# A change to a kernel

A Trainium2 kernel in raw Bass. Each change is traced through the code before it is run; then its result is given, and at the end why.

## The inputs

From the reference program:

~~~python
kernel_name = 'mk_gnn_resnorm_d1_gnn_r32_c02805'
_drawn_inputs = setup_inputs
def setup_inputs(seed: int=0):
    np.random.seed(seed)
    _w = jnp.asarray
    def _rec_inputs():
        import jax
        import jax.numpy as jnp
        _gk = jax.random.key(seed)
        x = -0.0005121 + 1.001 * jax.random.normal(jax.random.fold_in(_gk, 1), (50000, 64), jnp.float32)
        src = jax.random.randint(jax.random.fold_in(_gk, 2), (50000,), 0, 50000, jnp.int32)
        dst = jnp.minimum((50000 * jax.random.uniform(jax.random.fold_in(_gk, 3), (50000,)) ** 2.0).astype(jnp.int32), 49999)
        _o = jnp.argsort(dst, stable=True)
        src = src[_o]
        dst = dst[_o]
        edge_attr_64 = 0.000189758 + 1.00013 * jax.random.normal(jax.random.fold_in(_gk, 11), (50000, 64), jnp.float32)
        return (x, src, dst, edge_attr_64)
    x, src, dst, edge_attr_64 = _rec_inputs()
    def _L0_gnn_setup():
        import jax, jax.numpy as jnp
        import numpy as np
        N = 50000
        E = 25000
        D_IN = 64
        D_HID = 128
        EPS = 1e-07
        LN_EPS = 1e-05
        def _layer_norm(h, g, b):
            mu = jnp.mean(h, axis=-1, keepdims=True)
            var = jnp.mean((h - mu) ** 2, axis=-1, keepdims=True)
            return (h - mu) * jax.lax.rsqrt(var + LN_EPS) * g + b
        key = jax.random.key(seed)
        ks = jax.random.split(key, 10)
        x = jax.random.normal(ks[0], (N, D_IN), dtype=jnp.float32)
        edge_index = jax.random.randint(ks[1], (2, E), 0, N, dtype=jnp.int32)
        edge_attr = jax.random.normal(ks[2], (E, D_IN), dtype=jnp.float32)
        s1 = 1.0 / np.sqrt(D_IN)
        s2 = 1.0 / np.sqrt(D_HID)
        W1 = jax.random.uniform(ks[3], (D_HID, D_IN), jnp.float32, -s1, s1)
        b1 = jax.random.uniform(ks[4], (D_HID,), jnp.float32, -s1, s1)
        g1 = jnp.ones((D_HID,), jnp.float32)
        be1 = jnp.zeros((D_HID,), jnp.float32)
        W2 = jax.random.uniform(ks[5], (D_IN, D_HID), jnp.float32, -s2, s2)
        b2 = jax.random.uniform(ks[6], (D_IN,), jnp.float32, -s2, s2)
        return {'x': x, 'edge_index': edge_index, 'edge_attr': edge_attr, 'W1': W1, 'b1': b1, 'g1': g1, 'be1': be1, 'W2': W2, 'b2': b2}
    _L0_gnn_all = _L0_gnn_setup()
    _L0_gnn_in = {k: v for k, v in _L0_gnn_all.items() if k in ('W1', 'b1', 'g1', 'be1', 'W2', 'b2')}
    del _L0_gnn_all
    return {'x': x, 'src': src, 'dst': dst, 'edge_attr_64': edge_attr_64, 'L0_gnn_W1': _L0_gnn_in['W1'], 'L0_gnn_b1': _L0_gnn_in['b1'], 'L0_gnn_g1': _L0_gnn_in['g1'], 'L0_gnn_be1': _L0_gnn_in['be1'], 'L0_gnn_W2': _L0_gnn_in['W2'], 'L0_gnn_b2': _L0_gnn_in['b2']}
def setup_inputs(seed=0):
    import zlib
    import numpy as np
    out = dict(_drawn_inputs(seed))
    spreads = {'L0_gnn_g1': (1.0, 0.2), 'L0_gnn_be1': (0.0, 0.1)}
    factors = {}
    for name, (base, spread) in spreads.items():
        noise = np.random.default_rng([zlib.crc32(name.encode()), seed]).standard_normal(out[name].shape)
        drawn = base * np.exp(spread * noise) if base else spread * noise
        out[name] = jnp.asarray(drawn.astype(out[name].dtype))
    for name, factor in factors.items():
        out[name] = (out[name] * factor).astype(out[name].dtype)
    return out
~~~

## The kernel

This version passes the check below. Parts that the changes do not touch are left out, as marked.

~~~python
from contextlib import ExitStack
import concourse.bass as bass
from concourse import mybir
P = 128
C = 64
G = 4
GROUP = P * G
EPS = 1e-07
LN_EPS = 1e-05
NEVER = 1e30
ALU = mybir.AluOpType
ACT = mybir.ActivationFunctionType
F32 = mybir.dt.float32
BF16 = mybir.dt.bfloat16
I32 = mybir.dt.int32
AX_X = mybir.AxisListType.X
class Step:
    def __init__(self, turn, place, ring):
        self.turn = turn + place // ring
        self.slot = place % ring
        self.j = self.turn * ring + self.slot
        self.known = isinstance(turn, int)
class Slot:
    def __init__(self, turn, place, ring, steps):
        self.turn, self.place, self.ring, self.steps = turn, place, ring, steps
    def step(self, off):
        s = Step(self.turn, self.place + off, self.ring)
        if s.known and not 0 <= s.j < self.steps:
            return None
        return s
def pipeline(engine, body, steps, ring, before, after):
    lo = -(-(after + 2) // ring)
    hi = (steps - before - 1) // ring
    for i in range(-before, lo * ring):
        body(Slot(i // ring, i % ring, ring, steps))
    with engine.Fori(lo, hi) as turn:
        for place in range(ring):
            body(Slot(turn, place, ring, steps))
    for i in range(hi * ring, steps + after):
        body(Slot(i // ring, i % ring, ring, steps))
def wait(engine, sem, n):
    if isinstance(n, int) and n <= 0:
        return
    engine.wait_ge(sem, n)
def gnn_resnorm(nc, x, src, dst, edge_attr, W1, b1, g1, be1, W2, b2, out):
    N = x.shape[0]
    E = src.shape[0]
    F = W1.shape[0]
    assert x.shape[1] == C and F == P
    HALF = -(-E // (2 * GROUP)) * GROUP
    NI = HALF // GROUP
    TILES = HALF // P
    TG = TILES // 2
    NB = -(-N // GROUP)
    NC = NB * G
# ... lines 56 to 62 stand in the diff
    mask_dram = nc.dram_tensor("mask_dram", (4, HALF), BF16, kind="Internal").ap()
    seg_rows = nc.dram_tensor("seg_rows", (2 * HALF + 2, C), F32, kind="Internal").ap()
    with ExitStack() as ctx:
        def sb(name, shape, dt=F32):
            return ctx.enter_context(nc.sbuf_tensor(name, shape, dt))
        def sem(name):
            return ctx.enter_context(nc.semaphore(name))
        psum = ctx.enter_context(nc.psum_tensor("psum", [P, 8, 512], F32))
        ramp = sb("ramp", [P, P])
        ident = sb("ident", [P, P])
        minus_ident = sb("minus_ident", [P, P])
        center = sb("center", [P, P])
        mean_w = sb("mean_w", [P, P])
        ones = sb("ones", [P, P])
        before_w = sb("before_w", [P, P])
        node_ramp = sb("node_ramp", [P, P])
        col_ramp = sb("col_ramp", [P, NC])
        node_ids = sb("node_ids", [P, P], BF16)
        col_ids = sb("col_ids", [P, NC], BF16)
        raw = sb("raw", [P, 3, 4, P], I32)
        rawf = sb("rawf", [P, 3, 4, P])
        src_idx = sb("src_idx", [P, TILES, 2], I32)
        dst_f = sb("dst_f", [P, TILES, 2])
# ... lines 86 to 92 stand in the diff
        pick = sb("pick", [4, 2, P], BF16)
        mid_i = sb("mid_i", [P, 2], I32)
        mid_f = sb("mid_f", [P, 2])
        mid_cnt = sb("mid_cnt", [P, 4])
        mid_int = sb("mid_int", [P, 4], I32)
        w1_in = sb("w1_in", [P, 2, C])
        w2_in = sb("w2_in", [C, P])
        vecs = sb("vecs", [P, 3])
# ... lines 101 to 103 left out
        b2_row = sb("b2_row", [1, G, C])
        b2_rest = sb("b2_rest", [1, 2, G, C])
        b2_part = sb("b2_part", [1, 3, G, C], BF16)
# ... lines 107 to 115 stand in the diff
        e_exp = sb("e_exp", [P, 2, GROUP])
        c_exp = sb("c_exp", [P, 2, GROUP])
        e_msg = sb("e_msg", [P, 2, GROUP])
# ... lines 119 to 126 stand in the diff
        upto = sb("upto", [P, NB, G])
        block_n = sb("block_n", [P, NB])
        block_end = sb("block_end", [P, NB])
        block_0 = sb("block_0", [P, NB])
        some = sb("some", [P, NB, G])
        last_edge = sb("last_edge", [P, NB, G], I32)
# ... lines 133 to 144 left out
        z_log = sb("z_log", [P, 2, G])
        z_inv = sb("z_inv", [P, 2, G])
# ... lines 147 to 153 stand in the diff
        masks_made = sem("masks_made")
        masks_out = sem("masks_out")
        masks_here = sem("masks_here")
        idx_turned = sem("idx_turned")
        idx_made = sem("idx_made")
        w_turned = sem("w_turned")
# ... lines 160 to 170 stand in the diff
        maxed = sem("maxed")
        carried = sem("carried")
        drop_made = sem("drop_made")
        below_made = sem("below_made")
        c_made = sem("c_made")
        e_made = sem("e_made")
# ... lines 177 to 179 left out
        snapped = sem("snapped")
        log_made = sem("log_made")
        inv_made = sem("inv_made")
# ... lines 183 to 190 stand in the diff
        m_act = sem("m_act")
        merged_stored = sem("merged_stored")
        p_dve = sem("p_dve")
        p_pe = sem("p_pe")
# ... lines 195 to 216 left out
        out_stored = [sem(f"out_stored{i}") for i in range(R)]
        idx_ps = psum[:, 0:2, 0:4 * TG].rearrange("p a (g t) -> p a g t", g=4)
        w_ps = psum[:, 3, :]
        msg_ps = psum[:, 0:2, :]
        same_ps = psum[:, 2, :]
        drop_ps = psum[:, 3:5, :]
        back_ps = psum[:, 5, :]
        count_ps = psum[:, 6, 0:NC]
        small_ps = psum[:, 7, :]
# ... lines 226 to 229 left out
        def edge_rows(table, half, j):
            return table[bass.ds(j * GROUP + half * HALF, GROUP), :].rearrange("(k p) c -> p k c", p=P)
# ... lines 232 to 294 stand in the diff
            for q in range(2):
                for h in range(2):
# ... lines 297 to 299 left out
            sp.dma_start(masks[:, :], mask_dram).then_inc(masks_here, 16)
            sp.wait_ge(idx_made, 1)
# ... lines 302 to 312 stand in the diff
                        sp.dma_start(e_sum[:, s.slot, :, 0, :], edge_rows(edge_attr, 0, s.j)).then_inc(attr_here[s.slot], 16)
                        sp.dma_start(e_sum[:, s.slot, 0:full, 1, :], edge_attr[e0:e0 + full * P, :].rearrange(
                            "(k p) c -> p k c", p=P)).then_inc(attr_here[s.slot], 16)
                        sp.dma_start(e_sum[0:more, s.slot, full, 1, :], edge_attr[e0 + full * P:E, :]).then_inc(
                            attr_here[s.slot], 16)
                    else:
# ... lines 319 to 338 stand in the diff
                if s:
                    wait(sp, o_summed, s.j - 3)
                    sp.dma_start(last_slot[:, s.slot % 4, :], last_edge[:, bass.ds(s.j, 1), :].rearrange(
# ... lines 342 to 360 left out
        def _(pool):
# ... lines 362 to 372 left out
            pool.wait_ge(pads_set, 1)
            nc.gpsimd.memset(snap[:, :, :], 0.0).then_inc(zero_set, 1)
# ... lines 375 to 393 stand in the diff
                if s:
                    pool.wait_ge(last_here[s.slot], 16 * s.turn + 16)
                    wait(pool, o_summed, s.j - 3)
                    pool.sem_inc(gathers_open, 1)
                    for k in range(G):
                        nc.gpsimd.indirect_dma_start(
                            out=agg[:, s.slot % 4, k, :], out_offset=None, in_=seg_rows,
                            in_offset=bass.IndirectOffsetOnAxis(ap=last_slot[:, s.slot % 4, k:k + 1], axis=0),
# ... lines 402 to 404 left out
        def _(dve):
            v = nc.vector
            steps = [0]
            def then(ins, last=True):
                steps[0] += 1
                ins.then_inc(prep, 1)
                if last:
                    dve.wait_ge(prep, steps[0])
            dve.wait_ge(ramps_made, 6)
            then(v.memset(ones[:, :], 1.0), last=False)
# ... lines 415 to 420 stand in the diff
            then(v.tensor_copy(node_ids[:, :], node_ramp[:, :]), last=False)
            then(v.tensor_copy(col_ids[:, :], col_ramp[:, :]))
            for a in range(2):
                for h in range(2):
                    then(v.tensor_copy(pick[:, a, h * C:(h + 1) * C],
                                       ident[0:4, 2 * a + h:2 * a + h + 1].broadcast_to((4, C))), last=False)
# ... lines 427 to 437 stand in the diff
                return t[:, :, :].rearrange("p (g t) h -> p h g t", g=2)
            def idx(a):
                return idx_ps[:, a, :, :].rearrange("p (h g) t -> p h g t", h=2)
            for h in range(2):
                then(v.tensor_copy(by_tile(src_idx)[:, h], idx(0)[:, h]), last=False)
# ... lines 443 to 453 stand in the diff
            dve.wait_ge(idx_made, 1)
            then(v.tensor_tensor(mid_cnt[:, 1:2], mid_f[:, 0:1], mid_f[:, 1:2], ALU.is_equal))
# ... lines 456 to 473 left out
            then(v.tensor_tensor(b2_rest[:, 1], b2_rest[:, 0], b2_part[:, 1], ALU.subtract))
# ... lines 475 to 549 stand in the diff
            v.tensor_copy(mrg[:, 0:3], snap[:, bass.ds(turn_of, 1), :].rearrange("p a q -> p (a q)")).then_inc(m_dve, 1)
            dve.wait_ge(m_pe, 1)
            v.tensor_copy(mrg[0:C, 3:6], small_ps[0:C, 8:11]).then_inc(m_dve, 1)
# ... lines 553 to 560 left out
            v.scalar_tensor_tensor(mrg[0:C, 13:15], mrg[0:C, 4:6], mrg[0:C, 10:11], mrg[0:C, 11:13],
                                   ALU.mult, ALU.add).then_inc(m_dve, 1)
            dve.wait_ge(m_dve, 7)
# ... lines 564 to 593 stand in the diff
                    dve.wait_ge(agg_here[s.slot], 64 * s.turn + 64)
                    dve.wait_ge(x_here[s.slot], 16 * s.turn + 16)
                    wait(dve, o_turned, s.j - 1)
                    v.tensor_tensor(o_sum[:, s.slot % 2], agg[:, s.slot % 4], x_in[:, s.slot], ALU.add).then_inc(o_summed, 1)
                s = slot.step(-3)
                if s:
                    dve.wait_ge(hinv_made, s.j + 1)
                    wait(dve, y_made, s.j - 1)
                    v.scalar_tensor_tensor(h_n[:, s.slot % 2].rearrange("p r q n -> p r (q n)"), h_ps[:, s.slot % 4],
                                           b1_c[:, 0:1], inv[:, s.slot % 2], ALU.add, ALU.mult).then_inc(h_scaled, 1)
# ... lines 604 to 615 stand in the diff
                if s:
# ... lines 617 to 632 left out
        def _(pe):
            t = nc.tensor
            pe.wait_ge(consts_made, 1)
            for a in range(2):
# ... lines 637 to 642 stand in the diff
            t.transpose(w_ps[:, P:P + C], w2_in[:, :], ident[0:C, 0:C]).then_inc(w_turned, 1)
            pe.wait_ge(idx_made, 1)
            t.matmul(small_ps[:, 0:1], ones[:, :], mid_cnt[:, 0:1], start=True, stop=True).then_inc(mid_counted, 1)
            pe.wait_ge(w_made, 1)
            pe.wait_ge(masks_here, 16)
# ... lines 648 to 695 stand in the diff
            pe.wait_ge(weighed, NI)
            def nodes(slot):
# ... lines 698 to 723 left out
                if s:
                    pe.wait_ge(o_summed, s.j + 1)
                    wait(pe, o_copied, s.j)
                    for q in range(2):
                        ins = t.transpose(ot_ps[:, q * P:(q + 1) * P],
                                          o_sum[:, s.slot % 2, 2 * q:2 * q + 2, :].rearrange("p k c -> p (k c)"), ident[:, :])
                    ins.then_inc(o_turned, 1)
            pipeline(pe, nodes, NB, R, 0, 6)
        @block.scalar
# ... lines 733 to 767 stand in the diff
                    act.wait_ge(h_scaled, s.j + 1)
# ... lines 769 to 804 left out
def kernel(**inputs):
# ... lines 806 to 811 left out
    for name in _INS:
        a = _np.ascontiguousarray(inputs[name])
        arrays[f"in_{name}_dram"] = a
        args.append(nc.dram_tensor(f"in_{name}_dram", a.shape, _mybir.dt.from_np(a.dtype), kind="ExternalInput").ap())
    for i, (shape, dtype) in enumerate(_OUTS):
        dt = _mybir.dt.from_np(_np.dtype(dtype))
        args.append(nc.dram_tensor(f"out_{i}_dram", shape, dt, kind="ExternalOutput").ap())
# ... lines 819 to 822 left out
~~~

## The check

Each version is built for the chip and then run in the instruction-level simulator with its race detector on. The run must end, and the outputs must be finite and agree with the reference within bounds. A version can fail by a data race, a semaphore race, a deadlock, NaN or inf, wrong values, a read of memory that it has not written, or a refusal by the build. The simulator fills memory that was never written with NaN and refuses most reads of bytes that still belong to an earlier tile.

## Change 1, to the kernel above

~~~diff
--- before.py
+++ after.py
@@ -56,7 +56,9 @@
     assert TG <= P and NC % 2 == 0 and NC // 2 <= 256 and NC <= 512 and N < 65535
     ZERO_ROW = 2 * HALF
     SPARE_ROW = 2 * HALF + 1
+    RE = 4
     R = 8
+    EARLY = 2
     MID = HALF
     tail_nodes = (N - (NB - 1) * GROUP) // G
     assert (N - (NB - 1) * GROUP) % G == 0
@@ -86,7 +88,7 @@
         dst_i = sb("dst_i", [P, TILES, 2], I32)
         in_run = sb("in_run", [P, TILES])
         int_a = sb("int_a", [P, TILES, 2], I32)
-        dst_p = sb("dst_p", [P, TILES, 2])
+        minus_p = sb("minus_p", [P, TILES, 2])
         dst_c = sb("dst_c", [P, TILES, 2])
         same_rows = sb("same_rows", [P, 2, 4, P], BF16)
         masks = sb("masks", [4, HALF], BF16)
@@ -107,9 +109,8 @@
         ones_b = sb("ones_b", [1, P], BF16)
         eps_col = sb("eps_col", [P, 2])
         zero_row = sb("zero_row", [2, C])
-        src_slot = sb("src_slot", [P, 2, 2 * G], I32)
-        x_src = sb("x_src", [P, 2, G, 2, C])
-        e_sum = sb("e_sum", [P, 2, G, 2, C])
+        src_slot = sb("src_slot", [P, RE, G, 2], I32)
+        e_sum = sb("e_sum", [P, RE, G, 2, C])
         same_bc = sb("same_bc", [P, 2, GROUP])
         state = sb("state", [P, 2, 3, GROUP + 1])
         below = sb("below", [P, 2, GROUP])
@@ -119,8 +120,10 @@
         log_d = sb("log_d", [P, 2, GROUP])
         quot = sb("quot", [P, 2, GROUP])
         row_out = sb("row_out", [P, 2, G, 2, C])
+        off_p = sb("off_p", [P, 2 * G, P], BF16)
         hot_p = sb("hot_p", [P, 2, 2 * G, P], BF16)
         hot_c = sb("hot_c", [P, 2, 2 * G, NC], BF16)
+        one_col = sb("one_col", [P, 1])
         snap = sb("snap", [P, NI, 3])
         mrg = sb("mrg", [P, 16])
         count = sb("count", [P, NB, G])
@@ -147,7 +150,9 @@
         res = sb("res", [P, 4, G, C])
         pads_set = sem("pads_set")
         ramps_made = sem("ramps_made")
-        loaded = sem("loaded")
+        tiles_loaded = sem("tiles_loaded")
+        weights_loaded = sem("weights_loaded")
+        mask_cut = sem("mask_cut")
         zero_set = sem("zero_set")
         prep = sem("prep")
         consts_made = sem("consts_made")
@@ -160,11 +165,10 @@
         w_made = sem("w_made")
         mid_counted = sem("mid_counted")
         mid_made = sem("mid_made")
-        src_here = [sem(f"src_here{i}") for i in range(2)]
-        attr_here = [sem(f"attr_here{i}") for i in range(2)]
-        gathered = [sem(f"gathered{i}") for i in range(2)]
+        src_here = [sem(f"src_here{i}") for i in range(RE)]
+        attr_here = [sem(f"attr_here{i}") for i in range(RE)]
+        gathered = [sem(f"gathered{i}") for i in range(RE)]
         gathers_open = sem("gathers_open")
-        summed = sem("summed")
         turned = sem("turned")
         same_spread = sem("same_spread")
         same_copied = sem("same_copied")
@@ -183,8 +187,10 @@
         divided = sem("divided")
         turned_back = sem("turned_back")
         rows_made = sem("rows_made")
-        rows_stored = [sem(f"rows_stored{i}") for i in range(2)]
-        hot_made = sem("hot_made")
+        rows_stored = [sem(f"rows_stored{i}") for i in range(RE)]
+        off_made = sem("off_made")
+        hot_p_made = sem("hot_p_made")
+        hot_c_made = sem("hot_c_made")
         counted = sem("counted")
         m_dve = sem("m_dve")
         m_pe = sem("m_pe")
@@ -232,63 +238,40 @@
         def node_rows(table, j):
             return table[bass.ds(j * GROUP, GROUP), :].rearrange("(p k) c -> p k c", k=G)
         block = ctx.enter_context(nc.Block())
-        full_tiles = E // P
-        rest = E - full_tiles * P
-        groups = []
-        for g in range(4):
-            t0 = g * TG
-            n = max(0, min(TG, full_tiles - t0))
-            groups.append((t0, n, rest if 0 <= full_tiles - t0 < TG else 0))
-        n_loads = 0
-        for t0, n, r in groups:
-            n_loads += 2 * ((n > 0) + (r > 0))
-            n_loads += (1 if t0 in (0, 2 * TG) else 0) + (n > (t0 in (0, 2 * TG))) + (r > 0)
-        n_loads += 2 + 3 + 3 + G
+        full_tiles, rest = divmod(E, P)
+        whole = full_tiles // TG
+        over = full_tiles - whole * TG
+        assert whole == 3
+        def all_rows_stored(engine):
+            for i in range(RE):
+                engine.wait_ge(rows_stored[i], 32 * len(range(i, NI, RE)))
         @block.sync
         def _(sp):
+            def early(j):
+                for half in range(2):
+                    e0 = half * HALF + j * GROUP
+                    sp.dma_start(src_slot[:, j, :, half], src[e0:e0 + GROUP].rearrange("(k p) -> p k", p=P),
+                                 allow_slow_non_contiguous=True).then_inc(src_here[j], 16)
+            def tiles(a, table, shift):
+                if shift:
+                    sp.dma_start(raw[0:1, a, 0, 1:P], table[0:P - 1].rearrange("(t e) -> t e", t=1)).then_inc(tiles_loaded, 16)
+                    sp.dma_start(raw[1:TG, a, 0, :], table[P - 1:TG * P - 1].rearrange("(t e) -> t e", e=P)).then_inc(tiles_loaded, 16)
+                g0 = 1 if shift else 0
+                sp.dma_start(raw[0:TG, a, g0:whole, :], table[g0 * TG * P - shift:whole * TG * P - shift].rearrange(
+                    "(g t e) -> t g e", e=P, t=TG)).then_inc(tiles_loaded, 16)
+                e0 = whole * TG * P - shift
+                sp.dma_start(raw[0:over, a, whole, :], table[e0:e0 + over * P].rearrange(
+                    "(t e) -> t e", e=P)).then_inc(tiles_loaded, 16)
+                e0 += over * P
+                sp.dma_start(raw[over:over + 1, a, whole, 0:rest], table[e0:e0 + rest].rearrange(
+                    "(t e) -> t e", t=1)).then_inc(tiles_loaded, 16)
+            early(0)
             sp.wait_ge(pads_set, 1)
-            n = 0
-            for g, (t0, full, r) in enumerate(groups):
-                for a, table in enumerate((src, dst)):
-                    if full:
-                        sp.dma_start(raw[0:full, a, g, :], table[t0 * P:(t0 + full) * P].rearrange(
-                            "(t e) -> t e", e=P)).then_inc(loaded, 16)
-                        n += 1
-                    if r:
-                        e0 = (t0 + full) * P
-                        sp.dma_start(raw[full:full + 1, a, g, 0:r], table[e0:e0 + r].rearrange(
-                            "(t e) -> t e", t=1)).then_inc(loaded, 16)
-                        n += 1
-                first = 0
-                if t0 in (0, 2 * TG):
-                    e0 = t0 * P
-                    sp.dma_start(raw[0:1, 2, g, 1:P], dst[e0:e0 + P - 1].rearrange("(t e) -> t e", t=1)).then_inc(loaded, 16)
-                    n += 1
-                    first = 1
-                if full > first:
-                    e0 = (t0 + first) * P - 1
-                    sp.dma_start(raw[first:full, 2, g, :], dst[e0:e0 + (full - first) * P].rearrange(
-                        "(t e) -> t e", e=P)).then_inc(loaded, 16)
-                    n += 1
-                if r:
-                    e0 = (t0 + full) * P - 1
-                    sp.dma_start(raw[full:full + 1, 2, g, 0:r], dst[e0:e0 + r].rearrange(
-                        "(t e) -> t e", t=1)).then_inc(loaded, 16)
-                    n += 1
-            for c in range(2):
-                sp.dma_start(mid_i[:, c:c + 1], dst[MID - 1 + c:MID + c].rearrange("(a b) -> a b", a=1).broadcast_to((P, 1))).then_inc(loaded, 16)
-                n += 1
-            for c, v in enumerate((b1, g1, be1)):
-                sp.dma_start(vecs[:, c:c + 1], v.rearrange("(p a) -> p a", a=1)).then_inc(loaded, 16)
-                n += 1
-            sp.dma_start(w1_in[:, 0, :], W1).then_inc(loaded, 16)
-            sp.dma_start(w1_in[:, 1, :], W1).then_inc(loaded, 16)
-            sp.dma_start(w2_in[:, :], W2).then_inc(loaded, 16)
-            n += 3
-            for k in range(G):
-                sp.dma_start(b2_row[:, k, :], b2.rearrange("(a c) -> a c", a=1)).then_inc(loaded, 16)
-                n += 1
-            assert n == n_loads
+            tiles(1, dst, 0)
+            tiles(2, dst, 1)
+            tiles(0, src, 0)
+            for j in range(1, EARLY):
+                early(j)
             sp.wait_ge(zero_set, 1)
             sp.dma_start(seg_rows[ZERO_ROW:ZERO_ROW + 2, :], zero_row[:, :]).then_inc(merged_stored, 16)
             sp.wait_ge(masks_made, 2)
@@ -302,11 +285,14 @@
             def edges(slot):
                 s = slot.step(0)
                 if s:
-                    wait(sp, summed, s.j - 1)
-                    sp.dma_start(src_slot[:, s.slot, :], src_idx[:, bass.ds(s.j * G, G), :].rearrange(
-                        "p k h -> p (k h)")).then_inc(src_here[s.slot], 16)
-                    wait(sp, turned, s.j - 1)
-                    if s.known and s.j == NI - 1:
+                    wait(sp, turned, s.j - RE + 1)
+                    if s.known and s.j < EARLY:
+                        pass
+                    else:
+                        sp.dma_start(src_slot[:, s.slot, :, :], src_idx[:, bass.ds(s.j * G, G), :]).then_inc(src_here[s.slot], 16)
+                    if s.known and s.j < EARLY:
+                        pass
+                    elif s.known and s.j == NI - 1:
                         e0 = HALF + s.j * GROUP
                         full = (E - e0) // P
                         more = E - e0 - full * P
@@ -319,20 +305,13 @@
                         for half in range(2):
                             sp.dma_start(e_sum[:, s.slot, :, half, :], edge_rows(edge_attr, half, s.j)).then_inc(
                                 attr_here[s.slot], 16)
-                s = slot.step(-5)
+                s = slot.step(-7)
                 if s:
                     wait(sp, rows_made, s.j + 1)
                     for half in range(2):
-                        sp.dma_start(edge_rows(seg_rows, half, s.j), row_out[:, s.slot, :, half, :]).then_inc(
+                        sp.dma_start(edge_rows(seg_rows, half, s.j), row_out[:, s.slot % 2, :, half, :]).then_inc(
                             rows_stored[s.slot], 16)
-            pipeline(sp, edges, NI, 2, 0, 5)
-            sp.wait_ge(rows_stored[0], 32 * ((NI + 1) // 2))
-            sp.wait_ge(rows_stored[1], 32 * (NI // 2))
-            sp.wait_ge(m_dve, 9)
-            sp.wait_ge(merged_stored, 16)
-            row = sp.value_load(mid_int[0:1, 3:4], min_val=0, max_val=SPARE_ROW)
-            sp.dma_start(seg_rows[bass.ds(row, 1), :].rearrange("a c -> c a"), mrg[0:C, 15:16],
-                         allow_slow_non_contiguous=True).then_inc(merged_stored, 16)
+            pipeline(sp, edges, NI, RE, 0, 7)
             sp.wait_ge(p_dve, 10)
             def nodes(slot):
                 s = slot.step(0)
@@ -375,19 +354,18 @@
             def edges(slot):
                 s = slot.step(0)
                 if s:
-                    pool.wait_ge(src_here[s.slot], 16 * s.turn + 16)
-                    wait(pool, summed, s.j - 1)
+                    pool.wait_ge(src_here[s.slot], 16 * s.turn + (32 if s.slot < EARLY else 16))
+                    pool.wait_ge(attr_here[s.slot], 32 * s.turn + (48 if s.known and s.j == NI - 1 else 32))
                     pool.sem_inc(gathers_open, 1)
                     for k in range(G):
                         for half in range(2):
-                            n = 2 * k + half
                             nc.gpsimd.indirect_dma_start(
-                                out=x_src[:, s.slot, k, half, :], out_offset=None, in_=x,
-                                in_offset=bass.IndirectOffsetOnAxis(ap=src_slot[:, s.slot, n:n + 1], axis=0),
+                                out=e_sum[:, s.slot, k, half, :], out_offset=None, in_=x,
+                                in_offset=bass.IndirectOffsetOnAxis(ap=src_slot[:, s.slot, k, half:half + 1], axis=0),
+                                compute_op=ALU.add,
                             ).then_inc(gathered[s.slot], 16)
-            pipeline(pool, edges, NI, 2, 0, 0)
-            pool.wait_ge(rows_stored[0], 32 * ((NI + 1) // 2))
-            pool.wait_ge(rows_stored[1], 32 * (NI // 2))
+            pipeline(pool, edges, NI, RE, 0, 0)
+            all_rows_stored(pool)
             pool.wait_ge(merged_stored, 32)
             def nodes(slot):
                 s = slot.step(0)
@@ -415,6 +393,7 @@
             then(v.memset(mean_w[:, :], 1.0 / P), last=False)
             then(v.memset(eps_col[:, 0:1], EPS), last=False)
             then(v.memset(eps_col[:, 1:2], LN_EPS), last=False)
+            then(v.memset(one_col[:, :], 1.0), last=False)
             then(v.memset(state[:, 0, 0, 0:1], 0.0), last=False)
             then(v.tensor_scalar(ident[:, :], ramp[:, :], 0.0, None, ALU.is_equal), last=False)
             then(v.tensor_scalar(before_w[:, :], ramp[:, :], 0.0, None, ALU.is_gt), last=False)
@@ -427,11 +406,13 @@
             then(v.tensor_scalar(minus_ident[:, :], ident[:, :], -1.0, None, ALU.mult), last=False)
             then(v.tensor_scalar(center[:, :], ident[:, :], -1.0 / P, None, ALU.add), last=False)
             dve.wait_ge(prep, steps[0])
-            dve.wait_ge(loaded, 16 * n_loads)
+            dve.wait_ge(tiles_loaded, 176)
             v.tensor_copy(rawf[:, :, :, :], raw[:, :, :, :]).then_inc(consts_made, 1)
             dve.wait_ge(consts_made, 1)
             v.tensor_tensor(same_rows[:, 0], rawf[:, 1], rawf[:, 2], ALU.is_equal).then_inc(masks_made, 1)
             dve.wait_ge(masks_made, 1)
+            v.memset(same_rows[0:1, 0, 2, 0:1], 0.0).then_inc(mask_cut, 1)
+            dve.wait_ge(mask_cut, 1)
             v.tensor_scalar(same_rows[:, 1], same_rows[:, 0], -1.0, NEVER, ALU.add, ALU.mult).then_inc(masks_made, 1)
             dve.wait_ge(idx_turned, 1)
             def by_tile(t):
@@ -443,11 +424,12 @@
                 then(v.tensor_copy(by_tile(dst_f)[:, h], idx(1)[:, h]), last=False)
                 then(v.tensor_copy(by_tile(dst_i)[:, h], idx(1)[:, h]), last=h == 1)
             then(v.tensor_scalar(int_a[:, :, :], dst_i[:, :, :], 2, P - 1, ALU.arith_shift_right, ALU.bitwise_and))
-            then(v.tensor_copy(dst_p[:, :, :], int_a[:, :, :]))
+            then(v.tensor_scalar(minus_p[:, :, :], int_a[:, :, :], -1.0, None, ALU.mult))
             then(v.tensor_scalar(int_a[:, :, :], dst_i[:, :, :], 9, None, ALU.arith_shift_right))
             then(v.tensor_scalar(dst_c[:, :, :], int_a[:, :, :], float(G), float(-(NC // 2)), ALU.mult, ALU.add))
             then(v.tensor_scalar(int_a[:, :, :], dst_i[:, :, :], G - 1, None, ALU.bitwise_and))
             then(v.tensor_tensor(dst_c[:, :, :], dst_c[:, :, :], int_a[:, :, :], ALU.add))
+            dve.wait_ge(weights_loaded, 16 * 12)
             then(v.tensor_copy(mid_f[:, :], mid_i[:, :]))
             then(v.tensor_scalar(in_run[:, :], dst_f[:, :, 1], mid_f[:, 1:2], None, ALU.is_equal))
             v.tensor_reduce(mid_cnt[:, 0:1], in_run[:, :], AX_X, ALU.add).then_inc(idx_made, 1)
@@ -475,75 +457,93 @@
             then(v.tensor_copy(b2_part[:, 2], b2_rest[:, 1]))
             v.tensor_copy(b1_c[:, :], w_ps[:, P + C:P + C + 1]).then_inc(w_made, 1)
             column = dve.value_load(mid_int[0:1, 1:2], min_val=0, max_val=GROUP - 1)
+            def find_last_edges():
+                dve.wait_ge(counted, NI)
+                v.tensor_copy(count[:, :, :], count_ps.rearrange("p (b k) -> p b k", k=G)).then_inc(p_dve, 1)
+                dve.wait_ge(p_dve, 1)
+                v.tensor_copy(upto[:, :, 0], count[:, :, 0]).then_inc(p_dve, 1)
+                for k in range(1, G):
+                    dve.wait_ge(p_dve, k + 1)
+                    v.tensor_tensor(upto[:, :, k], upto[:, :, k - 1], count[:, :, k], ALU.add).then_inc(p_dve, 1)
+                dve.wait_ge(p_pe, 1)
+                v.tensor_copy(block_n[:, :], small_ps[:, 256:256 + NB]).then_inc(p_dve, 1)
+                dve.wait_ge(p_dve, 6)
+                v.tensor_tensor_scan(block_end[:, :], ones[:, 0:NB], block_n[:, :], 0.0, ALU.mult, ALU.add).then_inc(p_dve, 1)
+                dve.wait_ge(p_dve, 7)
+                v.tensor_tensor(block_0[:, :], block_end[:, :], block_n[:, :], ALU.subtract).then_inc(p_dve, 1)
+                dve.wait_ge(p_dve, 8)
+                v.tensor_tensor(block_0[:, :], block_0[:, :], small_ps[:, 128:128 + NB], ALU.add).then_inc(p_dve, 1)
+                v.tensor_scalar(some[:, :, :], count[:, :, :], 0.0, None, ALU.is_gt)
+                dve.wait_ge(p_dve, 9)
+                v.tensor_tensor(upto[:, :, :], upto[:, :, :], block_0[:, :].rearrange("p (b a) -> p b a", a=1).broadcast_to(
+                    (P, NB, G)), ALU.add).then_inc(mid_made, 1)
+                dve.wait_ge(mid_made, 1)
+                v.scalar_tensor_tensor(upto[:, :, :], upto[:, :, :], float(-1 - ZERO_ROW), some[:, :, :],
+                                       ALU.add, ALU.mult).then_inc(mid_made, 1)
+                dve.wait_ge(mid_made, 2)
+                v.tensor_scalar(last_edge[:, :, :], upto[:, :, :], float(ZERO_ROW), None, ALU.add).then_inc(p_dve, 1)
             def edges(slot):
-                s = slot.step(1)
-                if s:
-                    dve.wait_ge(gathered[s.slot], 128 * s.turn + 128)
-                    if s.known and s.j == NI - 1:
-                        dve.wait_ge(attr_here[s.slot], 32 * s.turn + 48)
-                    else:
-                        dve.wait_ge(attr_here[s.slot], 32 * s.turn + 32)
-                    v.tensor_tensor(e_sum[:, s.slot], e_sum[:, s.slot], x_src[:, s.slot], ALU.add).then_inc(summed, 1)
-                s = slot.step(0)
+                s = slot.step(0)
+                if s and s.known and s.j == NI - 1:
+                    find_last_edges()
                 if s:
                     dve.wait_ge(turned, s.j + 1)
                     dve.wait_ge(same_copied, s.j + 1)
                     wait(dve, carried, s.j)
                     wait(dve, drop_made, s.j - 1)
                     wait(dve, snapped, s.j - 1)
-                    v.tensor_tensor_scan(state[:, s.slot, 0, 1:], same_bc[:, s.slot, :], msg_ps[:, s.slot, :],
-                                         state[:, s.slot, 0, 0:1], ALU.mult, ALU.max).then_inc(maxed, 1)
+                    v.tensor_tensor_scan(state[:, s.slot % 2, 0, 1:], same_bc[:, s.slot % 2, :], msg_ps[:, s.slot % 2, :],
+                                         state[:, s.slot % 2, 0, 0:1], ALU.mult, ALU.max).then_inc(maxed, 1)
                 r = slot.step(-1)
                 if r:
                     dve.wait_ge(e_made, r.j + 1)
-                    v.scalar_tensor_tensor(e_msg[:, r.slot, :], msg_ps[:, r.slot, :], 0.0, e_exp[:, r.slot, :],
+                    v.scalar_tensor_tensor(e_msg[:, r.slot % 2, :], msg_ps[:, r.slot % 2, :], 0.0, e_exp[:, r.slot % 2, :],
                                            ALU.max, ALU.mult).then_inc(weighed, 1)
                     dve.wait_ge(c_made, r.j + 1)
                     wait(dve, log_made, r.j - 1)
                     first = r.known and r.j == 0
                     if not first:
                         dve.wait_ge(d_made, r.j)
-                    v.tensor_tensor_scan(state[:, r.slot, 1, 1:], c_exp[:, r.slot, :], e_exp[:, r.slot, :],
-                                         0.0 if first else state[:, 1 - r.slot, 1, GROUP:GROUP + 1],
+                    v.tensor_tensor_scan(state[:, r.slot % 2, 1, 1:], c_exp[:, r.slot % 2, :], e_exp[:, r.slot % 2, :],
+                                         0.0 if first else state[:, 1 - r.slot % 2, 1, GROUP:GROUP + 1],
                                          ALU.mult, ALU.add).then_inc(d_made, 1)
                 if s and not (s.known and s.j == NI - 1):
                     dve.wait_ge(maxed, s.j + 1)
                     wait(dve, drop_made, s.j)
-                    v.tensor_copy(state[:, 1 - s.slot, 0, 0:1], state[:, s.slot, 0, GROUP:GROUP + 1]).then_inc(carried, 1)
+                    v.tensor_copy(state[:, 1 - s.slot % 2, 0, 0:1], state[:, s.slot % 2, 0, GROUP:GROUP + 1]).then_inc(carried, 1)
                 if s:
                     dve.wait_ge(maxed, s.j + 1)
                     wait(dve, e_made, s.j - 1)
-                    v.scalar_tensor_tensor(below[:, s.slot, :], msg_ps[:, s.slot, :], 0.0, state[:, s.slot, 0, 1:],
+                    v.scalar_tensor_tensor(below[:, s.slot % 2, :], msg_ps[:, s.slot % 2, :], 0.0, state[:, s.slot % 2, 0, 1:],
                                            ALU.max, ALU.subtract).then_inc(below_made, 1)
-                    wait(dve, counted, s.j - 1)
-                    for k in range(G):
-                        for half in range(2):
-                            n = 2 * k + half
-                            v.tensor_scalar(hot_p[:, s.slot, n, :], node_ids[:, :], dst_p[:, bass.ds(s.j * G + k, 1), half],
-                                            None, ALU.is_equal)
-                            ins = v.tensor_scalar(hot_c[:, s.slot, n, :], col_ids[:, :],
-                                                  dst_c[:, bass.ds(s.j * G + k, 1), half], None, ALU.is_equal)
-                    ins.then_inc(hot_made, 1)
                 if r:
                     dve.wait_ge(weighed, r.j + 1)
                     if not first:
                         dve.wait_ge(a_made, r.j)
-                    v.tensor_tensor_scan(state[:, r.slot, 2, 1:], c_exp[:, r.slot, :], e_msg[:, r.slot, :],
-                                         0.0 if first else state[:, 1 - r.slot, 2, GROUP:GROUP + 1],
+                    v.tensor_tensor_scan(state[:, r.slot % 2, 2, 1:], c_exp[:, r.slot % 2, :], e_msg[:, r.slot % 2, :],
+                                         0.0 if first else state[:, 1 - r.slot % 2, 2, GROUP:GROUP + 1],
                                          ALU.mult, ALU.add).then_inc(a_made, 1)
                 q = slot.step(-2)
                 if q:
                     dve.wait_ge(inv_made, q.j + 1)
                     wait(dve, turned_back, q.j - 1)
-                    v.tensor_tensor(quot[:, q.slot, :], state[:, q.slot, 2, 1:], log_d[:, q.slot, :],
+                    v.tensor_tensor(quot[:, q.slot % 2, :], state[:, q.slot % 2, 2, 1:], log_d[:, q.slot % 2, :],
                                     ALU.mult).then_inc(divided, 1)
+                h = slot.step(2)
+                if h:
+                    wait(dve, counted, h.j - 1)
+                    for k in range(G):
+                        for half in range(2):
+                            ins = v.tensor_scalar(hot_c[:, h.slot % 2, 2 * k + half, :], col_ids[:, :],
+                                                  dst_c[:, bass.ds(h.j * G + k, 1), half], None, ALU.is_equal)
+                    ins.then_inc(hot_c_made, 1)
                 if r:
                     dve.wait_ge(a_made, r.j + 1)
                     dve.wait_ge(d_made, r.j + 1)
                     v.tensor_copy(snap[C:P, bass.ds(r.j, 1), :].rearrange("p a q -> p (a q)"),
-                                  state[C:P, r.slot, :, bass.ds(column + 1, 1)].rearrange("p q a -> p (q a)")).then_inc(snapped, 1)
+                                  state[C:P, r.slot % 2, :, bass.ds(column + 1, 1)].rearrange("p q a -> p (q a)")).then_inc(snapped, 1)
             dve.wait_ge(zero_set, 1)
-            pipeline(dve, edges, NI, 2, 1, 2)
+            pipeline(dve, edges, NI, RE, 2, 2)
             L = (NI - 1) % 2
             turn_of = dve.value_load(mid_int[0:1, 2:3], min_val=0, max_val=NI - 1)
             dve.wait_ge(snapped, NI)
@@ -564,30 +564,6 @@
             v.reciprocal(mrg[0:C, 12:13], mrg[0:C, 13:14]).then_inc(m_dve, 1)
             dve.wait_ge(m_dve, 8)
             v.tensor_scalar(mrg[0:C, 15:16], mrg[0:C, 14:15], mrg[0:C, 12:13], EPS, ALU.mult, ALU.add).then_inc(m_dve, 1)
-            dve.wait_ge(counted, NI)
-            v.tensor_copy(count[:, :, :], count_ps.rearrange("p (b k) -> p b k", k=G)).then_inc(p_dve, 1)
-            dve.wait_ge(p_dve, 1)
-            v.tensor_copy(upto[:, :, 0], count[:, :, 0]).then_inc(p_dve, 1)
-            for k in range(1, G):
-                dve.wait_ge(p_dve, k + 1)
-                v.tensor_tensor(upto[:, :, k], upto[:, :, k - 1], count[:, :, k], ALU.add).then_inc(p_dve, 1)
-            dve.wait_ge(p_pe, 1)
-            v.tensor_copy(block_n[:, :], small_ps[:, 256:256 + NB]).then_inc(p_dve, 1)
-            dve.wait_ge(p_dve, 6)
-            v.tensor_tensor_scan(block_end[:, :], ones[:, 0:NB], block_n[:, :], 0.0, ALU.mult, ALU.add).then_inc(p_dve, 1)
-            dve.wait_ge(p_dve, 7)
-            v.tensor_tensor(block_0[:, :], block_end[:, :], block_n[:, :], ALU.subtract).then_inc(p_dve, 1)
-            dve.wait_ge(p_dve, 8)
-            v.tensor_tensor(block_0[:, :], block_0[:, :], small_ps[:, 128:128 + NB], ALU.add).then_inc(p_dve, 1)
-            v.tensor_scalar(some[:, :, :], count[:, :, :], 0.0, None, ALU.is_gt)
-            dve.wait_ge(p_dve, 9)
-            v.tensor_tensor(upto[:, :, :], upto[:, :, :], block_0[:, :].rearrange("p (b a) -> p b a", a=1).broadcast_to(
-                (P, NB, G)), ALU.add).then_inc(mid_made, 1)
-            dve.wait_ge(mid_made, 1)
-            v.scalar_tensor_tensor(upto[:, :, :], upto[:, :, :], float(-1 - ZERO_ROW), some[:, :, :],
-                                   ALU.add, ALU.mult).then_inc(mid_made, 1)
-            dve.wait_ge(mid_made, 2)
-            v.tensor_scalar(last_edge[:, :, :], upto[:, :, :], float(ZERO_ROW), None, ALU.add).then_inc(p_dve, 1)
             def nodes(slot):
                 s = slot.step(0)
                 if s:
@@ -604,12 +580,9 @@
                 s = slot.step(-6)
                 if s:
                     dve.wait_ge(zinv_made, s.j + 1)
-                    if s.known:
-                        t = s.j - 4
-                        if t >= 0:
-                            dve.wait_ge(out_stored[t % R], 16 * (t // R) + 16)
-                    else:
-                        dve.wait_ge(out_stored[(s.slot - 4) % R], 16 * (s.turn + (s.slot - 4) // R) + 16)
+                    t = Step(s.turn, s.slot - 4, R)
+                    if not t.known or t.j >= 0:
+                        dve.wait_ge(out_stored[t.slot], 16 * t.turn + 16)
                     v.tensor_tensor(res[:, s.slot % 4], z[:, s.slot % 4], z_inv[:, s.slot % 2, :].rearrange(
                         "p (k a) -> p k a", a=1).broadcast_to((P, G, C)), ALU.mult).then_inc(normed, 1)
                 s = slot.step(-4)
@@ -637,6 +610,7 @@
                 for g in range(4):
                     ins = t.transpose(idx_ps[:, a, g, :], rawf[0:TG, a, g, :], ident[0:TG, 0:TG])
             ins.then_inc(idx_turned, 1)
+            pe.wait_ge(weights_loaded, 16 * 12)
             t.matmul(w_ps[:, 0:P], w1_in[:, :, :].rearrange("p a c -> p (a c)"),
                      center[:, :], start=True, stop=True)
             t.matmul(w_ps[:, P + C:P + C + 1], center[:, :], vecs[:, 0:1], start=True, stop=True)
@@ -648,48 +622,50 @@
             def edges(slot):
                 s = slot.step(1)
                 if s:
-                    pe.wait_ge(summed, s.j + 1)
+                    pe.wait_ge(gathered[s.slot], 128 * s.turn + 128)
                     wait(pe, weighed, s.j - 1)
                     for k in range(G):
-                        ins = t.transpose(msg_ps[:, s.slot, k * P:(k + 1) * P],
+                        ins = t.transpose(msg_ps[:, s.slot % 2, k * P:(k + 1) * P],
                                           e_sum[:, s.slot, k].rearrange("p h c -> p (h c)"), ident[:, :])
                     ins.then_inc(turned, 1)
                     wait(pe, same_copied, s.j)
                     t.matmul(same_ps, pick[:, 0, :], masks[:, bass.ds(s.j * GROUP, GROUP)],
                              start=True, stop=True).then_inc(same_spread, 1)
                 s = slot.step(0)
+                if s and s.known and s.j == NI - 1:
+                    pe.wait_ge(p_dve, 5)
+                    t.matmul(small_ps[:, 128:128 + NB], before_w[:, :], upto[:, :, G - 1], start=True, stop=True)
+                    t.matmul(small_ps[:, 256:256 + NB], ones[:, :], upto[:, :, G - 1], start=True, stop=True).then_inc(p_pe, 1)
                 if s:
                     pe.wait_ge(maxed, s.j + 1)
                     wait(pe, carried, s.j)
                     wait(pe, c_made, s.j - 1)
-                    t.matmul(drop_ps[:, s.slot, :], ident[:, :], state[:, s.slot, 0, 0:GROUP], start=True, stop=False,
+                    t.matmul(drop_ps[:, s.slot % 2, :], ident[:, :], state[:, s.slot % 2, 0, 0:GROUP], start=True, stop=False,
                              skip_group_check=True)
-                    t.matmul(drop_ps[:, s.slot, :], minus_ident[:, :], state[:, s.slot, 0, 1:], start=False, stop=False,
+                    t.matmul(drop_ps[:, s.slot % 2, :], minus_ident[:, :], state[:, s.slot % 2, 0, 1:], start=False, stop=False,
                              skip_group_check=True)
-                    t.matmul(drop_ps[:, s.slot, :], pick[:, 1, :], masks[:, bass.ds(s.j * GROUP, GROUP)],
+                    t.matmul(drop_ps[:, s.slot % 2, :], pick[:, 1, :], masks[:, bass.ds(s.j * GROUP, GROUP)],
                              start=False, stop=True, skip_group_check=True).then_inc(drop_made, 1)
-                r = slot.step(-1)
-                if r:
-                    pe.wait_ge(hot_made, r.j + 1)
-                    for n in range(2 * G):
-                        ins = t.matmul(count_ps, hot_p[:, r.slot, n, :], hot_c[:, r.slot, n, :],
-                                       start=(r.known and r.j == 0 and n == 0),
-                                       stop=(r.known and r.j == NI - 1 and n == 2 * G - 1), skip_group_check=True)
-                    ins.then_inc(counted, 1)
                 q = slot.step(-2)
                 if q:
                     pe.wait_ge(divided, q.j + 1)
                     wait(pe, rows_made, q.j)
                     for k in range(G):
-                        ins = t.transpose(back_ps[:, k * P:(k + 1) * P], quot[:, q.slot, k * P:(k + 1) * P], ident[:, :])
+                        ins = t.transpose(back_ps[:, k * P:(k + 1) * P], quot[:, q.slot % 2, k * P:(k + 1) * P], ident[:, :])
                     ins.then_inc(turned_back, 1)
-            pipeline(pe, edges, NI, 2, 1, 2)
+                h = slot.step(2)
+                if h:
+                    pe.wait_ge(hot_p_made, h.j + 1)
+                    pe.wait_ge(hot_c_made, h.j + 1)
+                    for n in range(2 * G):
+                        ins = t.matmul(count_ps, hot_p[:, h.slot % 2, n, :], hot_c[:, h.slot % 2, n, :],
+                                       start=(h.known and h.j == 0 and n == 0),
+                                       stop=(h.known and h.j == NI - 1 and n == 2 * G - 1), skip_group_check=True)
+                    ins.then_inc(counted, 1)
+            pipeline(pe, edges, NI, RE, 2, 2)
             pe.wait_ge(m_dve, 1)
             t.matmul(small_ps[0:C, 8:11], ident[:, C:P], mrg[:, 0:3], start=True, stop=True).then_inc(m_pe, 1)
             pe.wait_ge(m_dve, 2)
-            pe.wait_ge(p_dve, 5)
-            t.matmul(small_ps[:, 128:128 + NB], before_w[:, :], upto[:, :, G - 1], start=True, stop=True)
-            t.matmul(small_ps[:, 256:256 + NB], ones[:, :], upto[:, :, G - 1], start=True, stop=True).then_inc(p_pe, 1)
             pe.wait_ge(p_dve, 10)
             pe.wait_ge(rows_made, NI)
             pe.wait_ge(c_made, NI)
@@ -733,35 +709,71 @@
         def _(act):
             a = nc.scalar
             a.preload_act_table_set("natural_log_exp_and_others")
+            for j in range(EARLY):
+                for half in range(2):
+                    act.dma_start(e_sum[:, j, :, half, :], edge_rows(edge_attr, half, j)).then_inc(attr_here[j], 16)
+            for c in range(2):
+                act.dma_start(mid_i[:, c:c + 1], dst[MID - 1 + c:MID + c].rearrange(
+                    "(a b) -> a b", a=1).broadcast_to((P, 1))).then_inc(weights_loaded, 16)
+            act.dma_start(w1_in[:, 0, :], W1).then_inc(weights_loaded, 16)
+            act.dma_start(w1_in[:, 1, :], W1).then_inc(weights_loaded, 16)
+            act.dma_start(w2_in[:, :], W2).then_inc(weights_loaded, 16)
+            for c, table in enumerate((b1, g1, be1)):
+                act.dma_start(vecs[:, c:c + 1], table.rearrange("(p a) -> p a", a=1)).then_inc(weights_loaded, 16)
+            for k in range(G):
+                act.dma_start(b2_row[:, k, :], b2.rearrange("(a c) -> a c", a=1)).then_inc(weights_loaded, 16)
+            act.wait_ge(idx_made, 1)
+            def stored_before(s, back):
+                t = Step(s.turn, s.slot - back, RE)
+                if not t.known or t.j >= 0:
+                    act.wait_ge(rows_stored[t.slot], 32 * t.turn + 32)
             def edges(slot):
                 s = slot.step(1)
                 if s:
                     act.wait_ge(same_spread, s.j + 1)
                     wait(act, maxed, s.j - 1)
-                    a.activation(same_bc[:, s.slot, :], same_ps, ACT.Copy).then_inc(same_copied, 1)
+                    a.activation(same_bc[:, s.slot % 2, :], same_ps, ACT.Copy).then_inc(same_copied, 1)
                 s = slot.step(0)
                 if s:
                     act.wait_ge(drop_made, s.j + 1)
                     wait(act, a_made, s.j - 1)
-                    a.activation(c_exp[:, s.slot, :], drop_ps[:, s.slot, :], ACT.Exp).then_inc(c_made, 1)
+                    a.activation(c_exp[:, s.slot % 2, :], drop_ps[:, s.slot % 2, :], ACT.Exp).then_inc(c_made, 1)
                     act.wait_ge(below_made, s.j + 1)
-                    a.activation(e_exp[:, s.slot, :], below[:, s.slot, :], ACT.Exp).then_inc(e_made, 1)
+                    a.activation(e_exp[:, s.slot % 2, :], below[:, s.slot % 2, :], ACT.Exp).then_inc(e_made, 1)
                 r = slot.step(-1)
                 if r:
                     act.wait_ge(d_made, r.j + 1)
                     wait(act, divided, r.j - 1)
-                    a.activation(log_d[:, r.slot, :], state[:, r.slot, 1, 1:], ACT.Ln).then_inc(log_made, 1)
+                    a.activation(log_d[:, r.slot % 2, :], state[:, r.slot % 2, 1, 1:], ACT.Ln).then_inc(log_made, 1)
                     act.wait_ge(log_made, r.j + 1)
-                    a.activation(log_d[:, r.slot, :], log_d[:, r.slot, :], ACT.Exp, scale=-1.0).then_inc(inv_made, 1)
+                    a.activation(log_d[:, r.slot % 2, :], log_d[:, r.slot % 2, :], ACT.Exp, scale=-1.0).then_inc(inv_made, 1)
                 q = slot.step(-2)
                 if q:
                     act.wait_ge(turned_back, q.j + 1)
-                    wait(act, rows_stored[q.slot], 32 * q.turn)
-                    a.activation(row_out[:, q.slot].rearrange("p k h c -> p (k h c)"), back_ps, ACT.Identity,
+                    stored_before(q, 2)
+                    a.activation(row_out[:, q.slot % 2].rearrange("p k h c -> p (k h c)"), back_ps, ACT.Identity,
                                  bias=eps_col[:, 0:1]).then_inc(rows_made, 1)
-            pipeline(act, edges, NI, 2, 1, 2)
+                h = slot.step(2)
+                if h:
+                    wait(act, hot_p_made, h.j)
+                    for k in range(G):
+                        for half in range(2):
+                            ins = a.activation(off_p[:, 2 * k + half, :], node_ids[:, :], ACT.Abs,
+                                               bias=minus_p[:, bass.ds(h.j * G + k, 1), half])
+                    ins.then_inc(off_made, 1)
+                    act.wait_ge(off_made, h.j + 1)
+                    wait(act, counted, h.j - 1)
+                    a.activation(hot_p[:, h.slot % 2], off_p[:, :, :], ACT.Relu, scale=-1.0,
+                                 bias=one_col[:, 0:1]).then_inc(hot_p_made, 1)
+            pipeline(act, edges, NI, RE, 2, 2)
             act.wait_ge(m_dve, 5)
             a.activation(mrg[0:C, 9:11], mrg[0:C, 7:9], ACT.Exp).then_inc(m_act, 1)
+            row = act.value_load(mid_int[0:1, 3:4], min_val=0, max_val=SPARE_ROW)
+            act.wait_ge(m_dve, 9)
+            all_rows_stored(act)
+            act.wait_ge(merged_stored, 16)
+            act.dma_start(seg_rows[bass.ds(row, 1), :].rearrange("a c -> c a"), mrg[0:C, 15:16],
+                          allow_slow_non_contiguous=True).then_inc(merged_stored, 16)
             def nodes(slot):
                 s = slot.step(-3)
                 if s:
~~~

### Trace

1. Hunks in order.
 - Constants RE=4 and EARLY=2.
 - dst_p becomes minus_p.
 - x_src goes. e_sum and src_slot grow to 4 slots. off_p and one_col are new.
 - Semaphores: loaded splits in two; mask_cut, off_made, hot_p_made and hot_c_made are new; summed goes; the ring lists have 4 entries.
 - SP: new tile loads, early loads, ring 4, stores at step -7, the merged-row store removed.
 - Pool: gathers add into e_sum.
 - DVE: one_col, the mask cut, minus_p, find_last_edges inside the edge loop, hot_c two groups ahead, t through `Step`.
 - PE: waits gathered, the upto matmuls at the last group, counting at step 2.
 - ACT: loads, hot_p, stored_before, the merged-row store.

2. Sizes: E=N=50000, HALF=25088, NI=49, TILES=196, TG=98, NB=98, NC=392. `divmod(E, P)` gives 390 and 80, so whole=3 and over=96, and the assert holds. For dst, three DMAs cover groups 0..2, then rows 0..95 and row 96 with 80 values. For the shifted table, table[0:127] and table[127:12543] (97*128 values) fill group 0, table[12543:37631] fills groups 1 and 2, then come two more. The sum is 3+5+3=11 DMAs, and 176 is right.

3. Does the shifted load damage the second half's start? raw[0,2,2,0] now holds dst[25087], where a pad stood before. `v.memset(same_rows[0:1, 0, 2, 0:1], 0.0)` zeroes that equality between masks_made 1 and the NEVER row, and mask_cut is waited on. SP stores only at masks_made 2. The value is restored.

4. Weight loads: 2 mid_i, 3 matrices, 3 vectors and 4 b2 rows make 12, matching `16 * 12`. ACT issues them before any wait. DVE waits before mid_f, and PE waits before its w_ps matmuls. The idx transposes precede PE's wait, and ACT's wait on idx_made comes after its issues, so no cycle forms.

5. Source slots. early writes src_slot[:, j, :, half] from edge e0+128k+p, the same edge order as `edge_rows`. Slots 0 and 1 receive 32 each. Pool waits 16*turn+32 there: 32, then 48 at j=4. Slots 2 and 3 wait 16, then 32. The late copy moves [P,4,2] from src_idx after idx_made.

6. Attributes. Slots 0 and 1 get 32 from ACT, the others 32 from SP. j=48 is slot 0, turn 12: 12*32+48=432, and Pool waits 384+48. SP's Fori covers turns 3..11, the last j being 47, whose second-half rows end at 49664, inside E.

7. May an accumulating gather meet another access to its bytes? The Trainium skill's DMA page warns that the destination is read and later written with nothing holding it, and allows accumulate only from GpSimd. Here Pool issues it, and `pool.wait_ge(attr_here...)` asks for the full count. The eight gathers write disjoint [P,64] pieces, and 8*16=128 is PE's step. Slot reuse at j=4 waits turned 1; PE's transpose ran after all gathers of j=0, so both e_sum[0] and src_slot[0] are free. At j=48 SP waits turned 45, which covers j=44.

8. The partial group j=48 leaves k=3 and part of k=2 in half 1 unloaded. Those bytes hold the finite sum from j=44, and the gather adds another x row. They are past E at the tail, so no node's last row uses them. Not NaN.

9. Edge loop start (DVE, PE, ACT with before=2, after=2: Fori 1..10, tail 44..50). At i=-2 DVE makes hot_c[0], ACT makes off_p then hot_p[0], and PE counts with start=True, j=0 being known. At i=-1 PE turns group 0, and ACT copies same_bc and makes hot_p[1] after hot_p_made 1. At i=0 DVE scans after turned 1; hot group 2 waits counted 1. Middle i=20: hot 22 waits counted 21, done by PE at i=18. At i=46 j=48 is known and stop is set. PE's h follows its own turned_back, which ACT needs before its h, so that order does not lock.

10. hot_p value: Abs(id-p) is an integer below 128, exact in bf16; Relu(1-|d|) gives 1 or 0. The ScalarE page puts relu and abs in every table set. minus_p is a [P,1] fp32 bias. It, one_col and node_ids are written before idx_made, on which ACT waits. off_p is overwritten only after hot_p_made j and read after off_made j+1. hot_p waits counted j-1, so group j-2 has been read.

11. Is row_out safe? `Step(s.turn, s.slot - back, RE)` with q.j=2 gives slot 0, turn 0, threshold 32. At q.j=4 it gives slot 2, 32. Buffer j%2 was last used by j-2, so the match is exact. SP stores j-2 at iteration j+5, after turned j+2, which PE reaches at iteration j, before it needs rows from ACT at j+2. No cycle. all_rows_stored asks 416, 384, 384, 384; 13+12+12+12=49.

12. find_last_edges at DVE i=48 waits counted 49, produced at PE i=46. DVE raises p_dve to 5; PE at i=48 reaches `pe.wait_ge(p_dve, 5)` before it needs maxed 49, writes bank 7 and raises p_pe. PE i=47 needs only DVE i=47. DVE rewrites upto after p_pe, and p_dve ends at 10. No lock.

13. p_dve 10 now precedes the merge. Which accesses lost protection? PE's node work still waits m_dve 2 (small_ps read), rows_made, c_made and weighed 49. The below read of msg_ps finishes before e_made 49, hence before weighed 49. count_ps is read before p_dve 1. Lines 553-560 are left out; any bank 7 read there cannot be checked. SP only loads node inputs early; Pool still waits every row store and merged_stored 32.

14. Merged row: ACT loads mid_int after m_dve 5, long after DVE made it, then waits m_dve 9, every row store and merged_stored 16. SP's tail stores 41..48 before any node wait, so ACT cannot lock. DVE gets m_act before this wait.

15. Rest. `1 - r.slot % 2` parses as 1-(slot%2), and ring 4 keeps parity. The `Step` for out_stored reproduces j-4 with threshold 16*turn+16. Space: x_src frees 4096 bytes, e_sum adds 4096, off_p 2048, src_slot 64; growth is small. The semaphore total cannot be formed from the printed lines but rises by about a dozen.

16. Weighing: no fault followed from any step. The riskiest new access is the accumulating gather into e_sum, closed by Pool's attr_here wait and SP's turned wait. What remains is unseen lines that might lean on the later p_dve 10, and how the builder takes an accumulating gather. The forecast is a pass.

Verdict before the run: it passes the check (chance of passing: 83 in 100).

### Result

The version passed the check.

## Why change 1 passed

A near version deadlocked:

~~~text
DeadlockException: Deadlock detected!
simulate(): machine quiescent with 13 timeline(s) still parked — deadlock:
  Core 0: PE waits for DVE, DVE waits for PE.
  The program has branches, so an instruction said to be still to come may never run.
  Core 0: PE is stuck at I-3049 (EventSemaphore, just before kernel.py:639): maxed (Sem133) is 48 and must be >= 49. DVE I-2130 (TensorScalarPtr, kernel.py:495) would add 1, but comes 10 instructions after I-2111, where DVE is stuck.
  Core 0: DVE is stuck at I-2111 (TensorCopy, kernel.py:469): p_pe (Sem161) is 0 and must be >= 1. PE I-3055 (Matmult, kernel.py:648) would add 1, but comes 5 instructions after I-3049, where PE is stuck.
[cut]
~~~

From that version to this one:

~~~diff
--- before.py
+++ after.py
@@ -633,4 +633,8 @@
                              start=True, stop=True).then_inc(same_spread, 1)
                 s = slot.step(0)
+                if s and s.known and s.j == NI - 1:
+                    pe.wait_ge(p_dve, 5)
+                    t.matmul(small_ps[:, 128:128 + NB], before_w[:, :], upto[:, :, G - 1], start=True, stop=True)
+                    t.matmul(small_ps[:, 256:256 + NB], ones[:, :], upto[:, :, G - 1], start=True, stop=True).then_inc(p_pe, 1)
                 if s:
                     pe.wait_ge(maxed, s.j + 1)
@@ -643,8 +647,4 @@
                     t.matmul(drop_ps[:, s.slot % 2, :], pick[:, 1, :], masks[:, bass.ds(s.j * GROUP, GROUP)],
                              start=False, stop=True, skip_group_check=True).then_inc(drop_made, 1)
-                if s and s.known and s.j == NI - 1:
-                    pe.wait_ge(p_dve, 5)
-                    t.matmul(small_ps[:, 128:128 + NB], before_w[:, :], upto[:, :, G - 1], start=True, stop=True)
-                    t.matmul(small_ps[:, 256:256 + NB], ones[:, :], upto[:, :, G - 1], start=True, stop=True).then_inc(p_pe, 1)
                 q = slot.step(-2)
                 if q:
~~~

The easiest place to break is the last edge group, where DVE and PE now feed each other inside the loop. At s.j = 48 DVE runs `find_last_edges()` before its scan. It raises p_dve to 5, then stops at `dve.wait_ge(p_pe, 1)`. Only after that comes the scan that raises maxed to 49. In this version PE's step(0) for the same group first does `pe.wait_ge(p_dve, 5)`, runs the two `upto` matmuls and raises p_pe. Only then does it meet `pe.wait_ge(maxed, s.j + 1)`. The first wait, on counted 49, is met two PE iterations earlier, because counting runs at step(2).

The near version placed those matmuls after the drop_ps matmuls. Its message shows the cycle: PE was stuck with maxed at 48 of 49, and DVE with p_pe at 0 of 1. PE's I-3055, which would raise p_pe, came 5 instructions after its stuck wait; DVE's I-2130 came 10 after its own. Each engine takes its stream in order, so neither could advance. The cycle follows from the code's order and the message.

The accumulating gather is guarded separately. Pool waits for the full attr_here count, and SP refills a slot only after `wait(sp, turned, s.j - RE + 1)`.

On a chip. No chip run of this version is shown, and a pass in the simulator leaves that open.

The trace in hindsight. The forecast was right. Step 12 decided it: it traced p_dve 5, p_pe and maxed 49 in the order that the near version had reversed. One phrase there is false: "PE i=47 needs only DVE i=47". That trip also waits on Pool's gathered[0] at 1664 and on ACT's same_copied 48, c_made 46 and rows_made 45; none of these waits on DVE i=48, so the conclusion stands.

Step 16 ranked the gather as riskiest, while the near run failed at step 12's place. The pass settles for the checker the doubts about the builder's accumulating gather, space and the semaphore total. Step 13 left bank 7 reads in left-out lines open, and the check reported no fault there.

To carry over. When a block that exchanges semaphores between two engines moves into a pipelined loop, compare both engines' orders at that trip: each increment must come before any wait that the other engine can satisfy only after receiving it.
